# A change to a kernel

A Trainium2 kernel in raw Bass. Each change is traced through the code before it is run; then its result is given, and at the end why.

## The inputs

From the reference program:

~~~python
kernel_name = 'mk_adj_resnorm_d1_adj_r2_c05e53'
_drawn_inputs = setup_inputs
def setup_inputs(seed: int=0):
    np.random.seed(seed)
    _w = jnp.asarray
    def _rec_inputs():
        import jax
        import jax.numpy as jnp
        _gk = jax.random.key(seed)
        x = -0.0004039 + 1 * jax.random.normal(jax.random.fold_in(_gk, 1), (32, 256, 384), jnp.float32)
        _a = jax.random.bernoulli(jax.random.fold_in(_gk, 2), 0.03125, (32, 256, 256))
        _af = _a.astype(jnp.float32)
        adj = _af
        return (x, adj)
    x, adj = _rec_inputs()
    def _L0_gnn_setup():
        import jax, jax.numpy as jnp
        import numpy as np
        B, L, H = (8, 1024, 384)
        LN_EPS = 1e-12
        key = jax.random.key(seed)
        ks = jax.random.split(key, 10)
        hidden_state = jax.random.normal(ks[0], (B, L, H), dtype=jnp.float32)
        adjacency = jax.random.randint(ks[1], (B, L, L), 0, 2).astype(jnp.float32)
        bound = 1.0 / np.sqrt(H)
        W_left = jax.random.normal(ks[2], (H, H), dtype=jnp.float32) * np.sqrt(2.0 / (H + H))
        b_left = jax.random.uniform(ks[3], (H,), minval=-bound, maxval=bound, dtype=jnp.float32)
        W_self = jax.random.normal(ks[4], (H, H), dtype=jnp.float32) * np.sqrt(2.0 / (H + H))
        b_self = jax.random.uniform(ks[5], (H,), minval=-bound, maxval=bound, dtype=jnp.float32)
        W_right = jax.random.normal(ks[6], (H, H), dtype=jnp.float32) * np.sqrt(2.0 / (H + H))
        b_right = jax.random.uniform(ks[7], (H,), minval=-bound, maxval=bound, dtype=jnp.float32)
        gamma = jnp.ones((H,), dtype=jnp.float32)
        beta = jnp.zeros((H,), dtype=jnp.float32)
        return {'hidden_state': hidden_state, 'adjacency': adjacency, 'W_left': W_left, 'b_left': b_left, 'W_self': W_self, 'b_self': b_self, 'W_right': W_right, 'b_right': b_right, 'gamma': gamma, 'beta': beta}
    _L0_gnn_all = _L0_gnn_setup()
    _L0_gnn_in = {k: v for k, v in _L0_gnn_all.items() if k in ('W_left', 'b_left', 'W_self', 'b_self', 'W_right', 'b_right', 'gamma', 'beta')}
    del _L0_gnn_all
    return {'x': x, 'adj': adj, 'L0_gnn_W_left': _L0_gnn_in['W_left'], 'L0_gnn_b_left': _L0_gnn_in['b_left'], 'L0_gnn_W_self': _L0_gnn_in['W_self'], 'L0_gnn_b_self': _L0_gnn_in['b_self'], 'L0_gnn_W_right': _L0_gnn_in['W_right'], 'L0_gnn_b_right': _L0_gnn_in['b_right'], 'L0_gnn_gamma': _L0_gnn_in['gamma'], 'L0_gnn_beta': _L0_gnn_in['beta']}
def setup_inputs(seed=0):
    import zlib
    import numpy as np
    out = dict(_drawn_inputs(seed))
    spreads = {'L0_gnn_gamma': (1.0, 0.2), 'L0_gnn_beta': (0.0, 0.1)}
    factors = {'L0_gnn_b_self': 8.0}
    for name, (base, spread) in spreads.items():
        noise = np.random.default_rng([zlib.crc32(name.encode()), seed]).standard_normal(out[name].shape)
        drawn = base * np.exp(spread * noise) if base else spread * noise
        out[name] = jnp.asarray(drawn.astype(out[name].dtype))
    for name, factor in factors.items():
        out[name] = (out[name] * factor).astype(out[name].dtype)
    return out
~~~

## The kernel

This version passes the check below. Parts that the changes do not touch are left out, as marked.

~~~python
from contextlib import ExitStack
import concourse.bass as bass
from concourse import mybir
P = 128
UNROLL = 4
F32 = mybir.dt.float32
F32R = mybir.dt.float32r
ALU = mybir.AluOpType
ACT = mybir.ActivationFunctionType
AX = mybir.AxisListType.X
LN1_EPS = 1e-12
LN2_EPS = 1e-5
SUM_EPS = 1e-10
class Batch:
    def __init__(self, turn, u):
        self.turn, self.u = turn, u
        self.b = UNROLL * turn + u if isinstance(turn, int) else None
    def plus(self, d):
        return Batch(self.turn, self.u + d)
    def exists(self, batches):
        return self.b is None or 0 <= self.b < batches
    def n(self, per, c=0):
        return self.turn * (UNROLL * per) + (self.u * per + c)
    def slot(self, ring):
        return self.u % ring
    def loads(self, ring, c=0):
        return self.turn * (16 * UNROLL // ring) + 16 * (self.u // ring + c)
def every_batch(eng, batches, one):
    turns = batches // UNROLL
    for u in range(UNROLL):
        one(Batch(0, u))
    with eng.Fori(1, turns - 1) as turn:
        for u in range(UNROLL):
            one(Batch(turn, u))
    for u in range(UNROLL):
        one(Batch(turns - 1, u))
def gnn_resnorm(nc, x, x_t, adj, wt_left, b_left, wt_self, b_self, wt_right, b_right, gamma, beta, out):
    BATCHES, L, H = x.shape
    T = L // P
    C = H // P
# ... lines 41 to 49 stand in the diff
    ONE = H
    HE = H + 2
    R = 32
# ... lines 53 to 60 stand in the diff
            return ctx.enter_context(nc.sbuf_tensor(name, shape, dt))
        def psum(name, shape):
            return ctx.enter_context(nc.psum_tensor(name, shape, F32))
        def sem(name):
            return ctx.enter_context(nc.semaphore(name))
        ident = sb("ident", [P, P])
        zeros = sb("zeros", [P, HE], F32R)
        minus_half = sb("minus_half", [P, 2 * T])
        w_raw = [sb(f"w_raw{w}", [P, C, H]) for w in range(3)]
        w_hi = [sb(f"w_hi{w}", [P, C, H], F32R) for w in range(3)]
        w_lo = [sb(f"w_lo{w}", [P, C, H], F32R) for w in range(3)]
        bias = [sb(f"bias{w}", [P, HE]) for w in range(3)]
        gamma_sb = sb("gamma_sb", [P, H])
        beta_sb = sb("beta_sb", [P, H])
        x_sb = [sb(f"x_sb{i}", [P, T, H]) for i in range(UNROLL)]
        xt_sb = [sb(f"xt_sb{i}", [P, C, L]) for i in range(UNROLL)]
        adj_sb = [sb(f"adj_sb{i}", [P, T, L]) for i in range(UNROLL)]
        xt_hi = [sb(f"xt_hi{i}", [P, C, L], F32R) for i in range(UNROLL)]
        xt_lo = [sb(f"xt_lo{i}", [P, C, L], F32R) for i in range(UNROLL)]
# ... lines 80 to 85 left out
        delta = sb("delta", [P, T, L])
        on_diag = sb("on_diag", [P, T, P])
        turned = sb("turned", [P, Q * T * T * R])
        dt_raw = sb("dt_raw", [P, Q, T * T, R])
        cross_turned = sb("cross_turned", [P, Q * T * T * R])
        cross_raw = sb("cross_raw", [P, Q, T, T * R])
        dt_full = sb("dt_full", [P, 2, T * T, P], F32R)
# ... lines 93 to 104 left out
        normed = sb("normed", [P, T, H])
        scaled = sb("scaled", [P, T, H])
        shifted = sb("shifted", [P, T, H])
        ps_scores = [psum(f"ps_scores{i}", [P, T, L]) for i in range(2)]
        ps_proj = [psum(f"ps_proj{i}", [P, BANK]) for i in range(PBANKS)]
        ps_ctx = psum("ps_ctx", [P, T, BANK])
# ... lines 111 to 118 stand in the diff
        ident_ready = sem("ident_ready")
        minus_half_ready = sem("minus_half_ready")
        zeros_ready = sem("zeros_ready")
        ones_ready = sem("ones_ready")
        moments_ready = sem("moments_ready")
        w_hi_ready = sem("w_hi_ready")
        w_lo_ready = [sem(f"w_lo_ready{w}") for w in range(3)]
        banks_opened = sem("banks_opened")
        scores_ready = sem("scores_ready")
# ... lines 128 to 133 stand in the diff
        cross_loaded = sem("cross_loaded")
        proj_ready = sem("proj_ready")
        ctx_ready = sem("ctx_ready")
        xt_hi_ready = sem("xt_hi_ready")
        neg_max_ready = sem("neg_max_ready")
        exp_ready = sem("exp_ready")
        dt_hi_ready = sem("dt_hi_ready")
# ... lines 141 to 145 left out
        xt_lo_ready = sem("xt_lo_ready")
        delta_ready = sem("delta_ready")
        diag_ready = sem("diag_ready")
        dt_lo_ready = sem("dt_lo_ready")
# ... lines 150 to 157 left out
        stats2_ready = sem("stats2_ready")
# ... lines 159 to 172 left out
        x_rows = x.rearrange("b (t p) h -> b p t h", p=P)
        xt_rows = x_t.rearrange("b (c p) l -> b p c l", p=P)
        adj_rows = adj.rearrange("b (t p) m -> b p t m", p=P)
        out_rows = out.rearrange("b (t p) h -> b p t h", p=P)
        def bank(at, g):
            assert UNROLL * NG % PBANKS == 0
            return (at.u * NG + g) % PBANKS
        dt_dram = nc.dram_tensor("dt_dram", [P, Q * T * T * R], F32, kind="Internal")
        cross_dram = nc.dram_tensor("cross_dram", [P, Q * T * T * R], F32, kind="Internal")
        dt_rows, cross_rows = (d.rearrange("(a c) (q e) -> q c a e", c=R, q=Q) for d in (dt_dram, cross_dram))
        def last(at):
            return at.b == BATCHES - 1
        def order(at):
            return LAST_ORDER if last(at) else list(range(NG))
        block = ctx.enter_context(nc.Block())
        @block.sync
        def _(sp):
            def load(b, slot):
                sp.dma_start(x_sb[slot][:], x_rows[b]).then_inc(x_loaded[slot], 16)
                sp.dma_start(adj_sb[slot][:], adj_rows[b]).then_inc(adj_loaded[slot], 16)
# ... lines 193 to 202 stand in the diff
                sp.wait_ge(cross_turned_ready, at.n(1, 0))
                sp.dma_start(cross_dram[:], cross_turned[:]).then_inc(cross_stored, 16)
            def load_cross(at):
                sp.wait_ge(cross_stored, at.n(16, 0))
# ... lines 207 to 230 stand in the diff
                sp.dma_start(out_rows[at.n(1)], out_sb[at.slot(2)][:]).then_inc(stored[at.slot(2)], 16)
            def one(at):
                nxt, ahead, third = at.plus(1), at.plus(2), at.plus(3)
                if at.plus(-3).exists(BATCHES):
# ... lines 235 to 253 stand in the diff
            for b in (-3, -2):
                store(end.plus(b))
            final = end.plus(-1)
            for t in range(T):
                sp.wait_ge(out_ready, final.n(T, t + 1))
                if t == T - 1:
                    sp.wait_ge(last_half_ready, 1)
                sp.dma_start(out_rows[BATCHES - 1][:, t, :], out_sb[final.slot(2)][:, t, :]).then_inc(stored[final.slot(2)], 16)
            for i in range(2):
# ... lines 263 to 287 stand in the diff
                    for c in range(C):
                        mm = nc.tensor.matmul(ps_scores[at.slot(2)][:, t, :], xt(at, c, t * P, (t + 1) * P)[0], keys(xt(at, c, 0, L)[1]),
                                              start=(t == 0 and c == 0), stop=(c == C - 1), skip_group_check=True)
                mm.then_inc(cross_ready, 1)
            def squares(at):
                pe.wait_ge(cross_turned_ready, at.n(1, 0))
                for t in range(T):
                    for c in range(C):
                        mm = nc.tensor.matmul(ps_scores[at.slot(2)][:, t, :], xt(at, c, t * P, (t + 1) * P)[0], keys(xt(at, c, 0, L)[0]),
                                              start=False, stop=(c == C - 1), skip_group_check=True)
# ... lines 298 to 309 stand in the diff
                pe.wait_ge(ctx_seeded, at.n(T, t + 1))
                from_ = (dt_full, dt_left, dt_right)
                for which, blk, g in ATTEND[t]:
                    pe.wait_ge(proj_lo_ready, at.n(NSPLIT, g + 1))
                    hi, lo = (from_[which][:, half, blk, :] for half in range(2))
                    m_hi, m_lo = proj_hi[:, g, :], proj_lo[:, g, :]
                    for s, m in ((hi, m_hi), (hi, m_lo), (lo, m_hi)):
                        mm = nc.tensor.matmul(ps_ctx[:, t, 0:HE], s, m, start=False, stop=True, skip_group_check=True)
                mm.then_inc(ctx_ready, 1)
            pe.wait_ge(zeros_ready, 1)
            for to in (*(p[:, 0:HE] for p in ps_proj), *(ps_ctx[:, t, 0:HE] for t in range(T))):
                mm = nc.tensor.matmul(to, zeros[:, 0:P], zeros[:], start=True, stop=True)
            mm.then_inc(banks_opened, 1)
            pe.wait_ge(ident_ready, 1)
# ... lines 324 to 330 stand in the diff
                    squares(nxt)
                for i, g in enumerate(order(at)):
# ... lines 333 to 344 stand in the diff
            every_batch(pe, BATCHES, one)
        @block.scalar
        def _(act):
# ... lines 348 to 353 stand in the diff
                    nc.scalar.activation(ps_scores[at.slot(2)][:, t, :], ps_scores[at.slot(2)][:, t, :], ACT.Exp,
                                         bias=neg_max[:, t:t + 1], scale=-1.0,
# ... lines 356 to 366 stand in the diff
            def split_proj(at, g):
# ... lines 368 to 382 stand in the diff
                act.wait_ge(shift_ready, at.n(1, 1))
                for t in range(T):
                    nc.scalar.activation(normed[:, t, :], ps_ctx[:, t, 0:H], ACT.Identity, bias=shift[at.slot(2)][:, t:t + 1],
                                         scale=rstd[at.slot(2)][:, t:t + 1]).then_inc(normed_ready, 1)
            def outputs(at):
                nxt = at.plus(1).slot(2)
                act.wait_ge(shift_ready, at.n(1, 2))
                if at.plus(-2).exists(BATCHES):
                    act.wait_ge(stored[at.slot(2)], at.loads(2, 0))
                for t in range(T):
                    nc.scalar.activation(out_sb[at.slot(2)][:, t, :], y_sb[at.slot(2)][:, t, :], ACT.Identity,
# ... lines 394 to 426 stand in the diff
                seed_proj(at, 5)
                if last(at):
# ... lines 429 to 441 stand in the diff
                seed_ctx(at, 1)
                if nxt.exists(BATCHES):
                    seed_proj(nxt, 2)
                if second.exists(BATCHES) and not last(at):
                    outputs(second)
                if nxt.exists(BATCHES):
                    seed_proj(nxt, 3)
            every_batch(act, BATCHES, one)
            end = Batch(BATCHES // UNROLL, 0)
            outputs(end.plus(-2))
            final = end.plus(-1)
            y, to = y_sb[final.slot(2)], out_sb[final.slot(2)]
            rs, sh = rstd[end.slot(2)], shift[end.slot(2)]
            act.wait_ge(stored[final.slot(2)], final.loads(2, 0))
            for t, h in ((0, 0), (1, H // 2)):
                act.wait_ge(last_shift_ready, t + 1)
                nc.scalar.activation(to[:, t, h:H], y[:, t, h:H], ACT.Identity, bias=sh[:, T + t:T + t + 1],
                                     scale=rs[:, T + t:T + t + 1]).then_inc(out_ready, 1)
# ... lines 460 to 466 stand in the diff
                dve.wait_ge(cross_ready, at.n(1, 0))
                if at.b != 1:
                    dve.wait_ge(cross_stored, at.n(16, -16))
                nc.vector.transpose(cross_turned[:].rearrange("p (k t r) -> p t k r", t=T, r=R),
                                    ps_scores[at.slot(2)][:].rearrange("p t (k c) -> p t k c", c=R)
                                    ).then_inc(cross_turned_ready, 1)
            def finish_scores(at):
                if at.b != 0:
                    dve.wait_ge(cross_loaded, at.n(64, 0))
                dve.wait_ge(scores_ready, at.n(1, 1))
                nc.vector.memset(gate[:], 0.0)
                for t in range(T):
                    ps = ps_scores[at.slot(2)][:, t, :].rearrange("p (q e) -> p q e", q=Q)
                    other = cross_raw[:, :, t, :]
                    if at.b == 0:
                        other = zeros[:, 0:L].bitcast(F32).rearrange("p (q e) -> p q e", q=Q)
                    nc.vector.tensor_tensor_reduce(ps, ps, other, -SCALE, LARGEST, ALU.add, ALU.min, neg_max[:, t:t + 1]
                                                   ).then_inc(neg_max_ready, 1)
            def deltas(at):
                dve.wait_ge(adj_loaded[at.slot(UNROLL)], at.loads(UNROLL, 1))
                dve.wait_ge(exp_ready, at.n(T, T))
                for t in range(T):
                    d, a = (tile[:, t, :].rearrange("p (h q c) -> p h q c", q=Q, c=R) for tile in (delta, adj_sb[at.slot(UNROLL)]))
                    nc.vector.tensor_tensor(d, ps_scores[at.slot(2)][:, t, :].rearrange("p (q h c) -> p h q c", q=Q, c=R), a, ALU.mult
# ... lines 491 to 498 stand in the diff
                dve.wait_ge(delta_ready, at.n(T, T))
                for t in range(T):
                    nc.vector.scalar_tensor_tensor(on_diag[:, t, :], delta[:, t, t * P:(t + 1) * P], 1.0, ident[:],
                                                   ALU.mult, ALU.mult, accum_out=diag[at.slot(2)][:, t:t + 1]
                                                   ).then_inc(diag_ready, 1)
            def split_proj(at, g):
                dve.wait_ge(proj_hi_ready, at.n(NSPLIT, g + 1))
                nc.vector.tensor_tensor(proj_lo[:, g, 0:H], ps_proj[bank(at, g)][:, 0:H],
# ... lines 507 to 512 stand in the diff
            def context_stats(at, t):
                dve.wait_ge(ctx_ready, at.n(T, t + 1))
                nc.vector.bn_stats(stats1[:, t, :], ps_ctx[:, t, 0:H]).then_inc(stats1_ready, 1)
            def norm_variances(at):
                dve.wait_ge(stats1_ready, at.n(T, T))
                nc.vector.scalar_tensor_tensor(denom[:], z_sum[at.slot(2)][:], SUM_EPS, ps_ctx[:, :, ONE], ALU.mult, ALU.add
                                               ).then_inc(denom_ready, 1)
                for t in range(T):
                    nc.vector.bn_aggr(moments[:, t, :], stats1[:, t, :]).then_inc(moments1_ready, 1)
                dve.wait_ge(denom_ready, at.n(1, 1))
                nc.vector.scalar_tensor_tensor(eps[:, 0:T], denom[:], LN1_EPS, denom[:], ALU.mult, ALU.mult
                                               ).then_inc(eps_ready, 1)
            def norm_var_eps(at, moments1, moments2):
                dve.wait_ge(moments1_ready, moments1)
                if moments2 is not None:
                    dve.wait_ge(moments2_ready, moments2)
                dve.wait_ge(eps_ready, moments1_eps(at))
                nc.vector.tensor_tensor(var_eps[:], moments[:, :, 1], eps[:], ALU.add).then_inc(var_eps_ready, 1)
            def moments1_eps(at):
                return at.n(1, 1)
            def norm_shift(at):
                dve.wait_ge(rstd_ready, at.n(1, 1))
                nc.vector.scalar_tensor_tensor(shift[at.slot(2)][:], moments[:, :, 0], -1.0, rstd[at.slot(2)][:], ALU.mult, ALU.mult
                                               ).then_inc(shift_ready, 1)
            def residual(at, t):
                dve.wait_ge(shifted_ready[t], at.n(1, 1))
                if t == 0:
                    dve.wait_ge(x_loaded[at.slot(UNROLL)], at.loads(UNROLL, 1))
                nc.vector.scalar_tensor_tensor(y_sb[at.slot(2)][:, t, :], shifted[:, t, :], 0.0, x_sb[at.slot(UNROLL)][:, t, :],
                                               ALU.max, ALU.add).then_inc(y_ready, 1)
            def residual_stats(at, t):
                dve.wait_ge(y_ready, at.n(T, t + 1))
                nc.vector.bn_stats(stats2[:, t, :], y_sb[at.slot(2)][:, t, :]).then_inc(stats2_ready, 1)
# ... lines 546 to 554 stand in the diff
            nc.vector.memset(bias[SELF][:, ONE + 1:HE], 0.0).then_inc(ones_ready, 1)
            nc.vector.memset(proj_hi[:, :, ONE:ONE + 1].bitcast(F32), 1.0)
            nc.vector.memset(proj_hi[:, :, ONE + 1:HE].bitcast(F32), 0.0)
            nc.vector.memset(proj_lo[:, :, ONE:HE].bitcast(F32), 0.0)
# ... lines 559 to 618 stand in the diff
            own, nxt = final.slot(2), end.slot(2)
            def last_variance(t):
                dve.wait_ge(stats1_ready, final.n(T, t + 1))
                nc.vector.scalar_tensor_tensor(denom[:, t:t + 1], z_sum[own][:, t:t + 1], SUM_EPS, ps_ctx[:, t, ONE:ONE + 1],
# ... lines 623 to 629 left out
            def last_centre(t):
                nc.vector.scalar_tensor_tensor(scaled[:, t, :], ps_ctx[:, t, 0:H], moments[:, t, 0:1], gamma_sb[:],
                                               ALU.subtract, ALU.mult).then_inc(last_scaled_ready, 1)
            def last_residual(t):
# ... lines 634 to 640 left out
                dve.wait_ge(stats2_ready, final.n(T, t + 1))
# ... lines 642 to 651 left out
            dve.wait_ge(moments2_ready, second.n(T, T))
# ... lines 653 to 657 left out
            dve.wait_ge(x_loaded[final.slot(UNROLL)], final.loads(UNROLL, 1))
# ... lines 659 to 672 left out
            nc.vector.tensor_scalar(out_sb[own][:, 1, 0:H // 2], y_sb[own][:, 1, 0:H // 2], rstd[nxt][:, T + 1:T + 2],
                                    shift[nxt][:, T + 1:T + 2], ALU.mult, ALU.add).then_inc(last_half_ready, 1)
        @block.gpsimd
        def _(pool):
            nc.gpsimd.memset(ident[:], 0.0).then_inc(ident_zeroed, 1)
            nc.gpsimd.memset(minus_half[:], -0.5).then_inc(minus_half_ready, 1)
            pool.wait_ge(ident_zeroed, 1)
# ... lines 680 to 688 stand in the diff
                    for to, sign in ((dt_left, 1), (dt_right, -1)):
                        nc.gpsimd.affine_select(out=to[:, :, t, :], in_=dt_full[:, :, (T + 1) * t, :].bitcast(F32), compare_op=ALU.is_gt,
                                                fill=0.0, base=0, pattern=[[0, 2], [-sign, P]], channel_multiplier=sign
# ... lines 692 to 701 left out
            def one(at):
                before = at.plus(-1)
                if before.exists(BATCHES):
                    power(before)
                pool.wait_ge(dt_lo_ready, at.n(1, 1))
# ... lines 707 to 716 left out
            for i, (to, k) in enumerate(((rstd[0], T), (rstd[1], 1), (rstd[0], T + 1))):
                pool.wait_ge(last_var_ready, i + 1)
                nc.gpsimd.tensor_tensor(to[:, k:k + 1], var_eps[:, k:k + 1], minus_half[:, k:k + 1], ALU.pow).then_inc(last_rstd_ready, 1)
# ... lines 720 to 738 left out
~~~

## The check

Each version is built for the chip and then run in the instruction-level simulator with its race detector on. The run must end, and the outputs must be finite and agree with the reference within bounds. A version can fail by a data race, a semaphore race, a deadlock, NaN or inf, wrong values, a read of memory that it has not written, or a refusal by the build. The simulator fills memory that was never written with NaN and refuses most reads of bytes that still belong to an earlier tile.

## Change 1, to the kernel above

~~~diff
--- before.py
+++ after.py
@@ -41,9 +41,9 @@
     assert T == 2 and C == 3 and BATCHES % UNROLL == 0
     SCALE = 1.0 / float(H) ** 0.5
     LEFT, RIGHT, SELF = range(3)
-    WARM_UP = 16
+    WARM_UP = 4
     LARGEST = 3.0e38
-    GROUPS = [(LEFT, 0), (RIGHT, 0), (LEFT, 1), (RIGHT, 1), (SELF, 0), (SELF, 1)]
+    GROUPS = [(LEFT, 0), (LEFT, 1), (RIGHT, 0), (RIGHT, 1), (SELF, 0), (SELF, 1)]
     NG, NSPLIT, PBANKS = 6, 4, 4
     LAST_ORDER = [0, 1, 2, 4, 3, 5]
     BANK = 512
@@ -53,8 +53,8 @@
     Q = P // R
     FULL, MASK_LEFT, MASK_RIGHT = range(3)
     ATTEND = [
-        [(MASK_LEFT, 0, 0), (MASK_RIGHT, 0, 1), (FULL, 1, 2)],
-        [(FULL, 2, 1), (MASK_LEFT, 1, 2), (MASK_RIGHT, 1, 3)],
+        [(MASK_LEFT, 0, 0), (MASK_RIGHT, 0, 2), (FULL, 1, 1)],
+        [(FULL, 2, 2), (MASK_LEFT, 1, 1), (MASK_RIGHT, 1, 3)],
     ]
     with ExitStack() as ctx:
         def sb(name, shape, dt=F32):
@@ -111,8 +111,9 @@
         x_loaded = [sem(f"x_loaded{i}") for i in range(UNROLL)]
         xt_loaded = [sem(f"xt_loaded{i}") for i in range(UNROLL)]
         adj_loaded = [sem(f"adj_loaded{i}") for i in range(UNROLL)]
-        w_loaded = [sem(f"w_loaded{w}") for w in range(3)]
-        biases_loaded = sem("biases_loaded")
+        first_xt_loaded = [sem(f"first_xt_loaded{c}") for c in range(C - 1)] + [xt_loaded[0]]
+        w_loaded = [[sem(f"w_loaded{w}_{c}") for c in range(C)] for w in range(3)]
+        bias_loaded = [sem(f"bias_loaded{w}") for w in range(3)]
         vectors_loaded = sem("vectors_loaded")
         stored = [sem(f"stored{i}") for i in range(2)]
         ident_zeroed = sem("ident_zeroed")
@@ -128,6 +129,8 @@
         turned_ready = sem("turned_ready")
         turned_stored = sem("turned_stored")
         dt_loaded = sem("dt_loaded")
+        first_dt_ready = sem("first_dt_ready")
+        ctx_opened = sem("ctx_opened")
         cross_ready = sem("cross_ready")
         cross_turned_ready = sem("cross_turned_ready")
         cross_stored = sem("cross_stored")
@@ -193,10 +196,10 @@
             def load_xt(b, slot):
                 sp.dma_start(xt_sb[slot][:], xt_rows[b]).then_inc(xt_loaded[slot], 16)
             def store_turned(at):
-                sp.wait_ge(turned_ready, at.n(1, 1))
+                sp.wait_ge(turned_ready, at.n(1, 0))
                 sp.dma_start(dt_dram[:], turned[:]).then_inc(turned_stored, 16)
             def load_turned(at):
-                sp.wait_ge(turned_stored, at.n(16, 16))
+                sp.wait_ge(turned_stored, at.n(16, 0))
                 for q in range(Q):
                     sp.dma_start(dt_raw[q * R:(q + 1) * R].rearrange("p a k r -> p a (k r)"), dt_rows[q]).then_inc(dt_loaded, 16)
             def store_cross(at):
@@ -207,24 +210,30 @@
                 for q in range(Q):
                     sp.dma_start(cross_raw[q * R:(q + 1) * R].rearrange("p a h e -> p a (h e)"), cross_rows[q]
                                  ).then_inc(cross_loaded, 16)
-            sp.dma_start(xt_sb[0][:], xt_rows[0]).then_inc(xt_loaded[0], 16)
+            w_rows = [wt.rearrange("(c p) e -> p c e", p=P) for wt in (wt_left, wt_right, wt_self)]
             biases = (b_left, b_right, b_self)
-            for w, wt in ((LEFT, wt_left), (RIGHT, wt_right), (SELF, wt_self)):
-                sp.dma_start(w_raw[w][:], wt.rearrange("(c p) e -> p c e", p=P)).then_inc(w_loaded[w], 16)
-                if w == LEFT:
-                    for v in range(3):
-                        sp.dma_start(bias[v][:, 0:H], biases[v].partition_broadcast(P)).then_inc(biases_loaded, 16)
-                    sp.dma_start(adj_sb[0][:], adj_rows[0]).then_inc(adj_loaded[0], 16)
-                    load_xt(1, 1)
+            def load_weight(w):
+                for c in range(C):
+                    sp.dma_start(w_raw[w][:, c, :], w_rows[w][:, c, :]).then_inc(w_loaded[w][c], 16)
+            def load_bias(w):
+                sp.dma_start(bias[w][:, 0:H], biases[w].partition_broadcast(P)).then_inc(bias_loaded[w], 16)
+            for c in range(C):
+                sp.dma_start(xt_sb[0][:, c, :], xt_rows[0][:, c, :]).then_inc(first_xt_loaded[c], 16)
+            load_weight(LEFT)
+            load_bias(LEFT)
+            sp.dma_start(adj_sb[0][:], adj_rows[0]).then_inc(adj_loaded[0], 16)
+            load_weight(RIGHT)
+            load_bias(RIGHT)
+            load_xt(1, 1)
+            load_weight(SELF)
+            load_bias(SELF)
+            load_xt(2, 2)
+            sp.dma_start(adj_sb[1][:], adj_rows[1]).then_inc(adj_loaded[1], 16)
             for to, vector in ((gamma_sb, gamma), (beta_sb, beta)):
                 sp.dma_start(to[:], vector.partition_broadcast(P)).then_inc(vectors_loaded, 16)
-            load_xt(2, 2)
+            first = Batch(0, 0)
+            store_cross(first.plus(1))
             sp.dma_start(x_sb[0][:], x_rows[0]).then_inc(x_loaded[0], 16)
-            load(1, 1)
-            first = Batch(0, 0)
-            store_turned(first)
-            load_turned(first)
-            store_cross(first.plus(1))
             load_cross(first.plus(1))
             def store(at):
                 sp.wait_ge(out_ready, at.n(T, T))
@@ -235,19 +244,23 @@
                     store(at.plus(-3))
                 if third.exists(BATCHES):
                     if at.plus(-1).exists(BATCHES):
-                        sp.wait_ge(xt_lo_ready, at.n(1, 0))
+                        sp.wait_ge(xt_lo_ready, at.n(1, C - 1))
                     load_xt(third.n(1), third.slot(UNROLL))
+                if at.b == 0:
+                    store_cross(ahead)
+                    load_cross(ahead)
+                    sp.dma_start(x_sb[1][:], x_rows[1]).then_inc(x_loaded[1], 16)
                 if ahead.exists(BATCHES):
                     if at.plus(-2).exists(BATCHES):
                         sp.wait_ge(y_ready, at.n(T, -T))
                     load(ahead.n(1), ahead.slot(UNROLL))
                 if nxt.exists(BATCHES):
                     store_turned(nxt)
-                if ahead.exists(BATCHES):
+                if ahead.exists(BATCHES) and at.b != 0:
                     store_cross(ahead)
                 if nxt.exists(BATCHES):
                     load_turned(nxt)
-                if ahead.exists(BATCHES):
+                if ahead.exists(BATCHES) and at.b != 0:
                     load_cross(ahead)
             every_batch(sp, BATCHES, one)
             end = Batch(BATCHES // UNROLL, 0)
@@ -263,25 +276,33 @@
                 sp.wait_ge(stored[i], 16 * (BATCHES // 2 + (T - 1 if i == final.slot(2) else 0)))
         @block.tensor
         def _(pe):
-            def product(to, pairs, seeded):
-                passes = [(s[i], m[j]) for s, m in pairs for i, j in ((0, 0), (0, 1), (1, 0))]
-                for k, (stationary, moving) in enumerate(passes):
-                    mm = nc.tensor.matmul(to, stationary, moving, start=(k == 0 and not seeded),
-                                          stop=(k == len(passes) - 1), skip_group_check=seeded)
-                return mm
             def xt(at, c, a, b):
                 par = at.slot(UNROLL)
                 return xt_hi[par][:, c, a:b], xt_lo[par][:, c, a:b]
-            def scores(at):
-                pe.wait_ge(xt_lo_ready, at.n(1, 1))
-                for t in range(T):
-                    mm = product(ps_scores[at.slot(2)][:, t, :],
-                                 [(xt(at, c, t * P, (t + 1) * P), [keys(m) for m in xt(at, c, 0, L)]) for c in range(C)], False)
+            def first_scores(at):
+                for c in range(C):
+                    pe.wait_ge(xt_lo_ready, c + 1)
+                    for t in range(T):
+                        hi, lo = xt(at, c, t * P, (t + 1) * P)
+                        k_hi, k_lo = (keys(m) for m in xt(at, c, 0, L))
+                        for i, (stationary, moving) in enumerate(((hi, k_hi), (hi, k_lo), (lo, k_hi))):
+                            mm = nc.tensor.matmul(ps_scores[at.slot(2)][:, t, :], stationary, moving, start=(c == 0 and t == 0 and i == 0),
+                                                  stop=(c == C - 1 and i == 2), skip_group_check=True)
                 mm.then_inc(scores_ready, 1)
+            def first_turn(at):
+                pe.wait_ge(delta_ready, T)
+                for t in range(T):
+                    for h in range(T):
+                        k = T * t + h
+                        mm = nc.tensor.transpose(ps_ctx[:, 1, k * P:(k + 1) * P], delta[:, t, h * P:(h + 1) * P], ident[:])
+                mm.then_inc(first_dt_ready, 1)
+            def open_context(at):
+                pe.wait_ge(dt_lo_ready, 1)
+                nc.tensor.matmul(ps_ctx[:, 1, 0:HE], zeros[:, 0:P], zeros[:], start=True, stop=True).then_inc(ctx_opened, 1)
             def keys(tile):
                 return tile.rearrange("p (h q c) -> p q h c", q=Q, c=R)
             def cross(at):
-                pe.wait_ge(xt_lo_ready, at.n(1, 1))
+                pe.wait_ge(xt_lo_ready, at.n(1, C))
                 if at.b != 1:
                     pe.wait_ge(delta_ready, at.n(T, -T))
                 for t in range(T):
@@ -298,12 +319,15 @@
                 mm.then_inc(scores_ready, 1)
             def project(at, g):
                 w, t = GROUPS[g]
-                if at.b == 0 and t == 0:
-                    pe.wait_ge(w_lo_ready[w], 1)
                 pe.wait_ge(proj_seeded, at.n(NG, g + 1))
-                product(ps_proj[bank(at, g)][:, 0:H],
-                        [(xt(at, c, t * P, (t + 1) * P), (w_hi[w][:, c, :], w_lo[w][:, c, :])) for c in range(C)],
-                        True).then_inc(proj_ready, 1)
+                for c in range(C):
+                    if at.b == 0 and t == 0:
+                        pe.wait_ge(w_lo_ready[w], c + 1)
+                    hi, lo = xt(at, c, t * P, (t + 1) * P)
+                    for stationary, moving in ((hi, w_hi), (hi, w_lo), (lo, w_hi)):
+                        mm = nc.tensor.matmul(ps_proj[bank(at, g)][:, 0:H], stationary, moving[w][:, c, :], start=False, stop=True,
+                                              skip_group_check=True)
+                mm.then_inc(proj_ready, 1)
             def attend(at, t):
                 if t == 0:
                     pe.wait_ge(triangles_ready, at.n(2 * T, 2 * T))
@@ -324,7 +348,7 @@
             for _ in range(WARM_UP):
                 nc.tensor.transpose(ps_scores[1][:, 0, 0:P], ident[:], ident[:])
             first = Batch(0, 0)
-            scores(first)
+            first_scores(first)
             def one(at):
                 nxt, ahead = at.plus(1), at.plus(2)
                 if at.b != 0 and nxt.exists(BATCHES):
@@ -333,12 +357,16 @@
                     project(at, g)
                     if i == 3 and last(at):
                         attend(at, 0)
+                    if at.b == 0 and g == 1:
+                        first_turn(at)
                     if at.b == 0 and g == 3:
                         cross(nxt)
-                    if at.b == 0 and g == 4:
-                        squares(nxt)
-                    if g == 4 and ahead.exists(BATCHES):
+                    if g == 4 and at.b != 0 and ahead.exists(BATCHES):
                         cross(ahead)
+                if at.b == 0:
+                    open_context(at)
+                    squares(nxt)
+                    cross(ahead)
                 if not last(at):
                     attend(at, 0)
                 attend(at, 1)
@@ -348,6 +376,13 @@
             def split_xt(at):
                 act.wait_ge(xt_loaded[at.slot(UNROLL)], at.loads(UNROLL, 1))
                 nc.scalar.activation(xt_hi[at.slot(UNROLL)][:], xt_sb[at.slot(UNROLL)][:], ACT.Copy).then_inc(xt_hi_ready, 1)
+            def split_first_xt():
+                for c in range(C):
+                    act.wait_ge(first_xt_loaded[c], 16)
+                    nc.scalar.activation(xt_hi[0][:, c, :], xt_sb[0][:, c, :], ACT.Copy).then_inc(xt_hi_ready, 1)
+            def split_weight(w, c):
+                act.wait_ge(w_loaded[w][c], 16)
+                nc.scalar.activation(w_hi[w][:, c, :], w_raw[w][:, c, :], ACT.Copy).then_inc(w_hi_ready, 1)
             def exps(at):
                 act.wait_ge(neg_max_ready, at.n(T, T))
                 for t in range(T):
@@ -356,11 +391,15 @@
                                          accum_out=z_sum[at.slot(2)][:, t:t + 1]).then_inc(exp_ready, 1)
             def seed_proj(at, g):
                 w, _ = GROUPS[g]
+                if at.b == 0 and g == PBANKS:
+                    act.wait_ge(bias_loaded[w], 16)
                 if g >= PBANKS:
                     act.wait_ge(proj_lo_ready, at.n(NSPLIT, g - PBANKS + 1))
                 elif at.b != 0 and g + 2 < NSPLIT:
                     act.wait_ge(proj_lo_ready, at.n(NSPLIT, g + 2 + 1 - NSPLIT))
-                elif at.b != 0:
+                elif at.b == 0:
+                    act.wait_ge(bias_loaded[w], 16)
+                else:
                     act.wait_ge(ctx_seeded, at.n(T, g + 2 + 1 - NSPLIT - T))
                 to = HE if w == SELF else H
                 nc.scalar.activation(ps_proj[bank(at, g)][:, 0:to], bias[w][:, 0:to], ACT.Copy).then_inc(proj_seeded, 1)
@@ -368,15 +407,20 @@
                 act.wait_ge(proj_ready, at.n(NG, order(at).index(g) + 1))
                 nc.scalar.activation(proj_hi[:, g, 0:H], ps_proj[bank(at, g)][:, 0:H], ACT.Copy).then_inc(proj_hi_ready, 1)
             def split_delta(at):
-                act.wait_ge(dt_loaded, at.n(64, 64))
-                if at.b != 0:
+                if at.b == 0:
+                    act.wait_ge(first_dt_ready, 1)
+                    nc.scalar.activation(dt_full[:, 0, :, :].rearrange("p k e -> p (k e)"), ps_ctx[:, 1, :], ACT.Copy).then_inc(dt_hi_ready, 1)
+                else:
+                    act.wait_ge(dt_loaded, at.n(64, 0))
                     act.wait_ge(ctx_ready, at.n(T, 0))
-                nc.scalar.activation(dt_full[:, 0, :, :].rearrange("p k (a r) -> p k a r", a=Q),
-                                     dt_raw[:].rearrange("p a k r -> p k a r"), ACT.Copy).then_inc(dt_hi_ready, 1)
+                    nc.scalar.activation(dt_full[:, 0, :, :].rearrange("p k (a r) -> p k a r", a=Q),
+                                         dt_raw[:].rearrange("p a k r -> p k a r"), ACT.Copy).then_inc(dt_hi_ready, 1)
             def seed_ctx(at, t):
                 act.wait_ge(proj_ready, at.n(NG, order(at).index(NSPLIT + t) + 1))
                 if t == 0:
                     act.wait_ge(diag_ready, at.n(T, T))
+                if t == 1 and at.b == 0:
+                    act.wait_ge(ctx_opened, 1)
                 nc.scalar.activation(ps_ctx[:, t, 0:HE], ps_proj[bank(at, NSPLIT + t)][:, 0:HE], ACT.Copy,
                                      scale=diag[at.slot(2)][:, t:t + 1]).then_inc(ctx_seeded, 1)
             def normalise(at):
@@ -394,33 +438,48 @@
                                          bias=shift[nxt][:, T + t:T + t + 1], scale=rstd[nxt][:, T + t:T + t + 1]
                                          ).then_inc(out_ready, 1)
             first = Batch(0, 0)
-            split_xt(first)
+            split_first_xt()
+            for c in range(C):
+                split_weight(LEFT, c)
             act.wait_ge(banks_opened, 1)
             act.wait_ge(ones_ready, 1)
-            act.wait_ge(w_loaded[LEFT], 16)
-            nc.scalar.activation(w_hi[LEFT][:], w_raw[LEFT][:], ACT.Copy).then_inc(w_hi_ready, 1)
-            act.wait_ge(biases_loaded, 3 * 16)
-            for g in range(PBANKS):
+            for g in range(2):
                 seed_proj(first, g)
-            for w in (RIGHT, SELF):
-                act.wait_ge(w_loaded[w], 16)
-                nc.scalar.activation(w_hi[w][:], w_raw[w][:], ACT.Copy).then_inc(w_hi_ready, 1)
             exps(first)
+            for c in range(C):
+                split_weight(RIGHT, c)
+            for g in range(2, PBANKS):
+                seed_proj(first, g)
+            for g in range(2):
+                split_proj(first, g)
             split_xt(first.plus(1))
+            split_weight(SELF, 0)
+            seed_proj(first, 4)
+            for c in range(1, C):
+                split_weight(SELF, c)
+            seed_proj(first, 5)
+            split_delta(first)
             split_xt(first.plus(2))
+            for g in range(2, NSPLIT):
+                split_proj(first, g)
+            for t in range(T):
+                seed_ctx(first, t)
+            for g in range(2):
+                seed_proj(first.plus(1), g)
+            exps(first.plus(1))
+            for g in range(2, PBANKS):
+                seed_proj(first.plus(1), g)
+            split_xt(first.plus(3))
             def one(at):
                 nxt, third = at.plus(1), at.plus(3)
                 before, second = at.plus(-1), at.plus(-2)
                 if at.b == 0:
-                    split_proj(at, 0)
-                    split_delta(at)
-                else:
-                    split_delta(at)
-                    split_proj(at, 0)
-                if before.exists(BATCHES):
-                    normalise(before)
+                    return
+                split_delta(at)
+                split_proj(at, 0)
+                normalise(before)
                 split_proj(at, 1)
-                if at.b != 0 and nxt.exists(BATCHES):
+                if nxt.exists(BATCHES):
                     exps(nxt)
                 seed_proj(at, 4)
                 split_proj(at, 2)
@@ -429,13 +488,10 @@
                     outputs(second)
                     seed_ctx(at, 0)
                 split_proj(at, 3)
-                if at.b == 0:
-                    exps(nxt)
-                if nxt.exists(BATCHES):
-                    seed_proj(nxt, 0)
                 if not last(at):
                     seed_ctx(at, 0)
                 if nxt.exists(BATCHES):
+                    seed_proj(nxt, 0)
                     seed_proj(nxt, 1)
                 if third.exists(BATCHES):
                     split_xt(third)
@@ -460,7 +516,7 @@
         @block.vector
         def _(dve):
             def split_xt(at):
-                dve.wait_ge(xt_hi_ready, at.n(1, 1))
+                dve.wait_ge(xt_hi_ready, at.n(1, C))
                 nc.vector.tensor_tensor(xt_lo[at.slot(UNROLL)][:], xt_sb[at.slot(UNROLL)][:],
                                         xt_hi[at.slot(UNROLL)][:].bitcast(F32), ALU.subtract).then_inc(xt_lo_ready, 1)
             def turn_cross(at):
@@ -491,8 +547,8 @@
                                             ).then_inc(delta_ready, 1)
             def turn(at):
                 dve.wait_ge(delta_ready, at.n(T, T))
-                if at.b != 0:
-                    dve.wait_ge(turned_stored, at.n(16, 0))
+                if at.b != 1:
+                    dve.wait_ge(turned_stored, at.n(16, -16))
                 nc.vector.transpose(turned[:].rearrange("p (q k r) -> p k q r", q=Q, k=T * T),
                                     delta[:].rearrange("p t (h q c) -> p (t h) q c", q=Q, c=R)).then_inc(turned_ready, 1)
             def diagonal(at):
@@ -507,6 +563,10 @@
                                         proj_hi[:, g, 0:H].bitcast(F32), ALU.subtract).then_inc(proj_lo_ready, 1)
             def split_delta(at):
                 dve.wait_ge(dt_hi_ready, at.n(1, 1))
+                if at.b == 0:
+                    lo, hi = (dt_full[:, half, :, :].rearrange("p k e -> p (k e)") for half in (1, 0))
+                    nc.vector.tensor_tensor(lo, ps_ctx[:, 1, :], hi.bitcast(F32), ALU.subtract).then_inc(dt_lo_ready, 1)
+                    return
                 lo, hi = (dt_full[:, half, :, :].rearrange("p k (a r) -> p k a r", a=Q) for half in (1, 0))
                 nc.vector.tensor_tensor(lo, dt_raw[:].rearrange("p a k r -> p k a r"), hi.bitcast(F32),
                                         ALU.subtract).then_inc(dt_lo_ready, 1)
@@ -546,9 +606,9 @@
             def residual_moments(at):
                 for t in range(T):
                     nc.vector.bn_aggr(moments[:, T + t, :], stats2[:, t, :]).then_inc(moments2_ready, 1)
-            def split_weight(w):
-                dve.wait_ge(w_hi_ready, w + 1)
-                nc.vector.tensor_tensor(w_lo[w][:], w_raw[w][:], w_hi[w][:].bitcast(F32), ALU.subtract
+            def split_weight(w, c):
+                dve.wait_ge(w_hi_ready, C * w + c + 1)
+                nc.vector.tensor_tensor(w_lo[w][:, c, :], w_raw[w][:, c, :], w_hi[w][:, c, :].bitcast(F32), ALU.subtract
                                         ).then_inc(w_lo_ready[w], 1)
             nc.vector.memset(zeros[:].bitcast(F32), 0.0).then_inc(zeros_ready, 1)
             nc.vector.memset(bias[SELF][:, ONE:ONE + 1], 1.0)
@@ -559,60 +619,68 @@
             nc.vector.memset(eps[:], LN2_EPS)
             nc.vector.memset(moments[:], 1.0).then_inc(moments_ready, 1)
             first = Batch(0, 0)
-            split_xt(first)
-            split_weight(LEFT)
-            split_weight(RIGHT)
+            for c in range(C):
+                dve.wait_ge(xt_hi_ready, c + 1)
+                nc.vector.tensor_tensor(xt_lo[0][:, c, :], xt_sb[0][:, c, :], xt_hi[0][:, c, :].bitcast(F32), ALU.subtract
+                                        ).then_inc(xt_lo_ready, 1)
+            split_weight(LEFT, 0)
             finish_scores(first)
+            for c in range(1, C):
+                split_weight(LEFT, c)
             dve.wait_ge(moments_ready, 1)
             deltas(first)
-            turn(first)
+            for c in range(C):
+                split_weight(RIGHT, c)
+            for g in range(2):
+                split_proj(first, g)
+            split_xt(first.plus(1))
             dve.wait_ge(ident_ready, 1)
             diagonal(first)
-            split_xt(first.plus(1))
+            turn_cross(first.plus(1))
+            split_delta(first)
             split_xt(first.plus(2))
+            for g in range(2, NSPLIT):
+                split_proj(first, g)
+            turn_cross(first.plus(2))
+            finish_scores(first.plus(1))
+            deltas(first.plus(1))
+            turn(first.plus(1))
+            diagonal(first.plus(1))
+            split_xt(first.plus(3))
             def one(at):
                 before, second = at.plus(-1), at.plus(-2)
                 nxt, ahead, third = at.plus(1), at.plus(2), at.plus(3)
-                if before.exists(BATCHES):
-                    context_stats(before, 1)
-                    norm_variances(before)
-                    norm_var_eps(before, before.n(T, T), second.n(T, T) if second.exists(BATCHES) else None)
-                    split_delta(at)
-                    norm_shift(before)
+                if at.b == 0:
+                    context_stats(at, 0)
+                    return
+                context_stats(before, 1)
+                norm_variances(before)
+                norm_var_eps(before, before.n(T, T), second.n(T, T) if second.exists(BATCHES) else None)
+                split_delta(at)
+                norm_shift(before)
                 split_proj(at, 0)
-                if at.b == 0:
-                    split_delta(at)
-                    for g in range(1, NSPLIT):
-                        split_proj(at, g)
-                    turn_cross(nxt)
                 if nxt.exists(BATCHES):
                     finish_scores(nxt)
-                if at.b != 0:
-                    split_proj(at, 1)
+                split_proj(at, 1)
                 if nxt.exists(BATCHES):
                     deltas(nxt)
                     turn(nxt)
-                if at.b != 0:
-                    split_proj(at, 2)
-                    if not last(at):
-                        split_proj(at, 3)
-                if before.exists(BATCHES):
-                    residual(before, 0)
-                    residual_stats(before, 0)
+                split_proj(at, 2)
+                if not last(at):
+                    split_proj(at, 3)
+                residual(before, 0)
+                residual_stats(before, 0)
                 if ahead.exists(BATCHES):
                     turn_cross(ahead)
-                if before.exists(BATCHES):
-                    residual(before, 1)
-                    residual_stats(before, 1)
+                residual(before, 1)
+                residual_stats(before, 1)
                 if nxt.exists(BATCHES):
                     diagonal(nxt)
                 if third.exists(BATCHES):
                     split_xt(third)
-                if before.exists(BATCHES):
-                    dve.wait_ge(stats2_ready, before.n(T, T))
+                dve.wait_ge(stats2_ready, before.n(T, T))
                 context_stats(at, 0)
-                if before.exists(BATCHES):
-                    residual_moments(before)
+                residual_moments(before)
             every_batch(dve, BATCHES, one)
             end = Batch(BATCHES // UNROLL, 0)
             final, second = end.plus(-1), end.plus(-2)
@@ -680,9 +748,10 @@
             nc.gpsimd.affine_select(out=ident[:], in_=ident[:], compare_op=ALU.not_equal, fill=1.0, base=0,
                                     pattern=[[-1, P]], channel_multiplier=1).then_inc(ident_ready, 1)
             pool.wait_ge(minus_half_ready, 1)
-            pool.wait_ge(w_hi_ready, SELF + 1)
-            nc.gpsimd.tensor_tensor(w_lo[SELF][:], w_raw[SELF][:], w_hi[SELF][:].bitcast(F32), ALU.subtract
-                                    ).then_inc(w_lo_ready[SELF], 1)
+            for c in range(C):
+                pool.wait_ge(w_hi_ready, C * SELF + c + 1)
+                nc.gpsimd.tensor_tensor(w_lo[SELF][:, c, :], w_raw[SELF][:, c, :], w_hi[SELF][:, c, :].bitcast(F32), ALU.subtract
+                                        ).then_inc(w_lo_ready[SELF], 1)
             pool.wait_ge(vectors_loaded, 2 * 16)
             def triangles(at):
                 for t in range(T):
~~~

### Trace

1. Hunks in order.
 - Constants: WARM_UP 16 to 4; GROUPS reordered to L0, L1, R0, R1, S0, S1; ATTEND indices follow.
 - Semaphores: per-chunk `first_xt_loaded`, `w_loaded[w][c]`, `bias_loaded[w]`, new `first_dt_ready`, `ctx_opened`.
 - Sync: turned thresholds lowered by one batch; prologue loads split; batch 0's turned round trip removed; cross(2) moved ahead in batch 0.
 - Tensor: `first_scores`, `first_turn` into `ps_ctx[:, 1, :]`, `open_context`, per-chunk `project`.
 - Scalar: batch 0 unrolled into the prologue; `split_delta` reads PSUM for batch 0.
 - Vector: same unrolling; xt counts use C for batch 0.
 - Pool: `w_lo[SELF]` by chunk.

2. GROUPS against ATTEND. Row 0 needs left mask with L0 (g 0), right mask with R0 (now g 2), full block 1 with L1 (now g 1). Row 1: FULL block 2 was g 1 = R0, now g 2 = R0; MASK_LEFT 1 was L1, now 1; R1 stays 3. All agree. LAST_ORDER [0,1,2,4,3,5] with attend(0) at i == 3: g 0, 1, 2 and S0 are projected. Row 0 needs 0, 2, 1, so it suffices.

3. xt counts. Batch 0 gives 3 increments of `xt_hi_ready` and `xt_lo_ready`, each later batch 1. Batch b is complete at b+3 = `at.n(1, C)`. Vector `split_xt` waits `n(1, C)`: b=1 gives 4, right. Sync before reloading third waits `n(1, C-1)` = b+2, which is batch b-1 complete; slot (b+3)%4 = (b-1)%4. But xt slot b-1 is also read by PE for squares and projections; the earlier threshold named xt_lo too, and the DMA overwrites only `xt_sb`, read by scalar and vector alone. Batch 0 loads third=3 with no wait into slot 3, unused. `xt_loaded[0]` gets 16 from chunk c=2 only, so `loads` for batch 4 = 32 still holds.

4. Is `split_xt` of scalar overwriting `xt_hi` slot while PE reads? Batch 3 goes to slot 3, fresh. Batch 4 is written in one(1) after seed_ctx(1,0), behind proj_ready of S0 of batch 1, hence after batch 0's projections in PE order. Closed.

5. Weights. Scalar order of `w_hi_ready`: LEFT 3, RIGHT 3, SELF 3, so C*w+c+1 matches. PE waits `w_lo_ready[w] >= c+1` when t == 0, which comes first in the new order for each w. Pool waits 7, 8, 9. Bias: seed g 0 and g 2 wait `bias_loaded`, g 1 and 3 too, g 4 waits for SELF's; g 5 follows on the same queue. `ones_ready` is waited on. Banks: (u*6+g)%4.

6. Turned counts. Batch 0 no longer turns, so batch 1 makes turned_ready 1: `n(1,0)` = 1. turned_stored 16: `n(16,0)` = 16. dt_loaded 64 = `n(64,0)`. Vector `turn` for b=2 waits `n(16,-16)` = 16; b=1 skips it. In batch 1 the symbolic trip starts at turn 1, b=4: 48, three stores, right. `turned` overwritten at b=2 while load reads dt_dram: the store of b=2 must not overtake load of b=1 from `dt_dram`. Sync waits turned_ready 2; `turn(2)` comes in vector one(1) after split_delta(1), which waits dt_hi_ready, which waits dt_loaded 64. Ordered.

7. Is `dt_raw` reload of b=2 ordered after split_delta(1) reads? It follows turned_ready 2, behind vector split_delta(1). Scalar's read is earlier. Closed.

8. Sync order in the prologue: `store_cross(first.plus(1))` waits cross_turned_ready 1, `x_sb[0]`, then load_cross(1) waits cross_stored 16. Then one(0): load_xt(3), store_cross(2) waits cross_turned_ready 2; load_cross(2) waits cross_stored 32. `load_cross(2)` overwrites `cross_raw`, read by finish_scores(1). What orders it? turn_cross(2) precedes finish_scores(1) on vector:
 `turn_cross(first.plus(2))` / `finish_scores(first.plus(1))`.
 So cross_turned_ready 2 is reached before finish_scores(1) reads `cross_raw`. Sync then stores, waits 32, and writes `cross_raw` with batch 2's data, with no wait on neg_max_ready or exp_ready. In the old order, vector one(0) ran turn_cross(1), finish_scores(1), then turn_cross(2) later, so the cross_turned 2 signal followed the read. Also does store_cross's `cross_dram` write conflict with load_cross(1)'s reads from `cross_dram`?

9. First, test step 8's chain: finish_scores(1) waits `cross_loaded >= n(64,0)` = 64. turn_cross(2) itself waits cross_ready 2 and cross_stored `n(16,-16)` = 16 for b=2, the first store. It does not wait cross_loaded. So the second store (to `cross_dram`) is issued with no wait for load_cross(1)'s four reads of `cross_dram`: sync never waits cross_loaded. The Trainium skill's DMA page says two DMAs on one queue are not ordered in completion, only the semaphore orders them. In the steady state, turn_cross(ahead) follows finish_scores(nxt) with its cross_loaded wait, which closes both hazards.

10. Could some other edge order them? PE's cross(2) in one(0) sits after squares(1), open_context, and waits `delta_ready >= n(T,-T)` = 2, satisfied by batch 0's deltas. squares(1) waits cross_turned_ready 1. open_context waits dt_lo_ready 1, from vector split_delta(0), which rests on first_dt_ready and dt_hi_ready. None depends on cross_loaded. Vector between turn_cross(1) and turn_cross(2): split_delta, split_xt(2), split_proj 2 and 3; waits dt_hi, xt_hi, proj_hi, none linked to cross_loaded. `load_turned` links come only with batch 1. The `x_sb[1]` load comes after. So DRAM write against read, and `cross_raw` write of batch 2 against finish_scores(1)'s read, stand unordered.

11. The DRAM overlap arises first in time: store 2 against load 1, before load_cross(2) is issued, which needs cross_stored 32.

12. Remaining: `first_turn` writes 512 columns of `ps_ctx[:, 1, :]`, one 2 KiB bank, fp32 from SBUF. Scalar reads after first_dt_ready and vector after dt_hi_ready, so no collision; open_context after dt_lo_ready restores the bits; seed_ctx(0,1) waits ctx_opened. seed_ctx(0,0) writes the other bank. ident for first_turn was waited on before warm-up. finish_scores(1) scores are written by cross(1) with squares(1) after turn_cross(1). cross(2) into slot 0 after exps(0) and deltas(0) by delta_ready 2. Deadlock check: exps(1) on scalar follows seed_proj(1, 0..1), which for g = 0 waits `proj_lo_ready` 3 and for g = 1 waits 4, fed by vector split_proj 2, 3 before finish_scores(1). Closed.

13. The missing edge between load_cross(1) and cross batch 2 is present on every schedule as an ordering gap. The forecast is a race failure, with the memory race first (`cross_dram`, then `cross_raw`).

Verdict before the run: it fails with a data race (chance of passing: 8 in 100).

### Result

The version failed with a data race.

~~~text
RaceCondition: Single-core race (core 0)
WRITE(cross_dram) without proper synchronization with prior op READ(cross_dram) that updates cross_loaded to 16, but this WRITE only waited on cross_loaded >= 0. Both are SDMA packets (numbered per (queue, engine) ring, over the whole run, in the order their producers registered them): prior is packets on HWDGE queue of SP (qSPDynamicHW) engines 0,1,2,3,4,5,6,7,8,9,10,11,12,13,14,15 (#23 on engine 0); current is packets on HWDGE queue of SP (qSPDynamicHW) engines 0,1,2,3,4,5,6,7,8,9,10,11,12,13,14,15 (#28 on engine 0): the two DMAs spray these bytes over their engines differently (or the simul [cut]
Prior Instruction I-77 :  SP DMACopy wait:S[cross_stored]>=16 out=[dt.float32@cross_raw_set:[[512, 32], [128, 4], [1, 128]]] in=[dt.float32@cross_dram_set:[[512, 32], [16384, 4], [1, 128]]] queue=qSPDynamicHW mode=Copy oob_is_err=True cce_op=AluOpType.bypass single_packet=False ant_dge_precooked=True  update:S[cross_loaded]+=16
Current Instruction I-83 :  SP DMACopy wait:S[cross_turned_ready]>=2 out=[dt.float32@cross_dram_set:[[512, 128], [1, 512]]] in=[dt.float32@cross_turned_set:[[512, 128], [1, 512]]] queue=qSPDynamicHW mode=Copy oob_is_err=True cce_op=AluOpType.bypass single_packet=False ant_dge_precooked=True  update:S[cross_stored]+=16
~~~

## Trying a fix

Steps 8 to 10 found this: I-77 is batch 1's `load_cross`, reading `cross_dram`; I-83 is batch 2's `store_cross`, behind only `cross_turned_ready` >= 2. Calling `finish_scores(first.plus(1))` before `turn_cross(first.plus(2))` puts that signal behind the wait for `cross_loaded` >= 64 and the `cross_raw` read.

~~~diff
--- before.py
+++ after.py
@@ -642,6 +642,6 @@
             for g in range(2, NSPLIT):
                 split_proj(first, g)
+            finish_scores(first.plus(1))
             turn_cross(first.plus(2))
-            finish_scores(first.plus(1))
             deltas(first.plus(1))
             turn(first.plus(1))
~~~

Batch 2's store and load now follow all four loads of batch 1 and the reads of `cross_raw`. No count changes. `finish_scores(first.plus(1))` needs only `squares(nxt)` and the prologue's `load_cross`, neither behind batch 2's turn, so no deadlock cycle appears. The remaining risk is a second fault in the large prologue or in left-out lines. Chance of passing: 86 in 100.

The patched version passed the check.

The run confirms that calling `finish_scores(first.plus(1))` first closes the race and that no second fault or deadlock shows in the check; the patched version was not run on a chip. It cures the fault. It gives up the chance for batch 2's cross turn, store and load to run ahead of `finish_scores` of batch 1. The later turns in `one(at)` already stand in this order.

## Why change 1 failed

The sync queue never waits on `cross_loaded`, so the order between the loads of one batch and the next store has to come through the vector engine. Before the change, vector's `one(at)` ran `finish_scores(nxt)` first and `turn_cross(ahead)` later, so the increment that released the store already carried the wait for 64.

Within one ring a later write comes after an earlier read, but nothing is ordered across engines, and the message says, with an alternative that is cut off, that the two DMAs spray these bytes differently. The Trainium skill's DMA page gives the completion semaphore as the order to rely on. A chip is therefore exposed too, since a load of batch 1 could return batch 2's bytes; not run.

The trace in hindsight. The forecast was right. Steps 8 and 9 decided it, naming the `cross_dram` store beside the loads of batch 1; step 10 looked for another edge and found none. The message confirms the `cross_dram` pair. It does not show the `cross_raw` overwrite, which rests on the same missing edge; the patched version does not have it, because its `finish_scores` comes first.

Step 6 misplaces "b=4: 48, three stores": `turn` at b=4 waits `n(16,-16)` = 64 - 16 = 48, and that is indeed three stores, but the symbolic trip's vector call is `turn(nxt)`, so its first is b=5, 64, four stores. Step 3's "read by scalar and vector alone" assumes that the left-out Pool lines do not read `xt_sb`.

To carry over. When a prologue is unrolled and calls are reordered, check for each DMA that overwrites a reused buffer, in DRAM or on the chip, that some chain of waits still puts it after the completion of the earlier accesses. Here that chain ran through `cross_turned_ready`, which the kernel above increments for batch 2 only behind the wait on `cross_loaded`.
